# A change to a kernel

A Trainium2 kernel in raw Bass. Each change is traced through the code before it is run; then its result is given, and at the end why.

## The inputs

The reference program's inputs, by name, type and shape:

~~~text
x: float32 [16, 128, 512]
ctx_2048: float32 [16, 128, 512]
L0_attn_gamma: float32 [512]
L0_attn_Wq: float32 [512, 2048]
L0_attn_Wkv: float32 [512, 256]
L0_attn_Wo: float32 [2048, 512]
L0_xattn_w_in: float32 [384, 128]
L0_xattn_b_in: float32 [384]
L0_xattn_w_out: float32 [128, 128]
L0_xattn_b_out: float32 [128]
L0_xattn_w_ct: float32 [128, 128]
L0_xattn_b_ct: float32 [128]
L0_ffn_gate_w: float32 [2816, 512]
L0_ffn_down_w: float32 [512, 1408]
L0_ffn_gate_norm_w: float32 [512]
L0_ffn_down_norm_w: float32 [1408]
~~~

## The kernel

This version passes the check below. Parts that the changes do not touch are left out, as marked.

~~~python
import numpy as np
from contextlib import ExitStack
import concourse.bass as bass
from concourse import mybir
F32 = mybir.dt.float32
F32R = mybir.dt.float32r
BF16 = mybir.dt.bfloat16
ALU = mybir.AluOpType
ACT = mybir.ActivationFunctionType
AX = mybir.AxisListType
P = 128
B = 16
D = 512
KD = D // P
EPS = 1e-5
BIG = 1e30
H = 16
DH = 128
NG = 2
G = B // NG
HG = 4
U = H // HG
F = 1408
KF = F // P
def done(i, per, n, start=0):
    return i * per + n + 1 + start
def free(i, per, n):
    return i * per + n + 1
NQ = H * DH
PIECES = [(0, i * F, (i + 1) * F) for i in range(2 * KD)] + [(1, a * D, min(a + 3, KF) * D) for a in range(0, KF, 3)]
# ... lines 31 to 34 left out
def load_piece(sp, dram, n, to):
    i, lo, hi = PIECES[n]
    if i == 0:
        k, at = divmod(lo, 2 * F)
        return sp.dma_start(to[:, 0:hi - lo], dram["gateT"][k * P:(k + 1) * P, at:at + hi - lo])
    src = dram["downT"][lo // D * P:hi // D * P, :].rearrange("(k p) n -> p k n", p=P)
    return sp.dma_start(to[:, 0:hi - lo].rearrange("p (k n) -> p k n", n=D), src)
def norm_scales(nc, t, again, ctx):
    pool_done = ctx.enter_context(nc.semaphore("pool_done"))
    dve_done = ctx.enter_context(nc.semaphore("dve_done"))
    mv_done = ctx.enter_context(nc.semaphore("mv_done"))
    mean, var = t["mv"][:, :, 0], t["mv"][:, :, 1]
    half = t["half"][:, 0:1].to_broadcast([P, B])
    def gpsimd_part(pool):
        pool.wait_ge(dve_done, 1)
        pool.tensor_tensor(t["r1"][:, :], t["ve"][:, :], half, ALU.pow).then_inc(pool_done, 1)
        if again:
            pool.wait_ge(dve_done, 4)
            pool.tensor_tensor(t["r2"][:, :], t["ve"][:, :], half, ALU.pow).then_inc(pool_done, 1)
    def vector_part(dve, meanwhile=(lambda: None, lambda: None)):
# ... lines 55 to 57 left out
        dve.tensor_scalar(t["ve"][:, :], var, EPS, None, ALU.add).then_inc(dve_done, 1)
        meanwhile[0]()
        dve.wait_ge(pool_done, 1)
        if again:
            dve.tensor_tensor(t["r2"][:, :], t["r1"][:, :], t["r1"][:, :], ALU.mult).then_inc(dve_done, 1)
            dve.wait_ge(dve_done, 2)
            dve.tensor_tensor(t["r3"][:, :], t["r2"][:, :], var, ALU.mult).then_inc(dve_done, 1)
            dve.wait_ge(dve_done, 3)
            dve.tensor_scalar(t["ve"][:, :], t["r3"][:, :], EPS, None, ALU.add).then_inc(dve_done, 1)
            meanwhile[1]()
            dve.wait_ge(pool_done, 2)
            dve.tensor_tensor(t["scale"][:, :], t["r1"][:, :], t["r2"][:, :], ALU.mult).then_inc(dve_done, 1)
            dve.wait_ge(dve_done, 5)
        else:
            dve.tensor_copy(t["scale"][:, :], t["r1"][:, :]).then_inc(dve_done, 1)
            dve.wait_ge(dve_done, 2)
# ... lines 74 to 156 stand in the diff
    PAIRS = H // 2
# ... lines 158 to 163 stand in the diff
            return ctx.enter_context(nc.sbuf_tensor(f"a_{name}", shape, dt))
        def sem(name):
            return ctx.enter_context(nc.semaphore(f"a_{name}"))
        def bank(name):
            return ctx.enter_context(nc.psum_tensor(name, [P, 512], F32))
# ... lines 169 to 171 left out
        Yb = [bank(f"Yb{i}") for i in range(2)]
        xh = sb("xh", [P, NG, D], F32)
        xTh = sb("xTh", [P, KD, TK], F32R)
        xTl = sb("xTl", [P, KD, TK], F32R)
# ... lines 176 to 180 left out
        ql = [sb(f"ql{i}", [P, HG, TK], F32R) for i in range(2)]
        rot = [sb(f"rot{i}", [P, 512], F32) for i in range(2)]
        turned = sb("turned", [P, 512], F32)
        rmax = sb("rmax", [P, 16], F32)
# ... lines 185 to 196 stand in the diff
        xT_hi, v_hi = sem("xT_hi"), sem("v_hi")
        rot_parts, rot_ready, qh_ready, ql_ready = sem("rot_parts"), sem("rot_ready"), sem("qh_ready"), sem("ql_ready")
        s_full, s_shifted = sem("s_full"), sem("s_shifted")
        rmax_ready, mparts_ready, negm_ready = sem("rmax_ready"), sem("mparts_ready"), sem("negm_ready")
# ... lines 201 to 207 stand in the diff
            return not isinstance(g, int) or 0 <= g < G
        def before(g, s, k):
            return (g, s - k) if s >= k else (g - 1, s - k + STEPS)
# ... lines 211 to 221 left out
        def pairs_at(g, par, s):
            own = [(g, par, s + 3)] if s + 3 < PAIRS else []
# ... lines 224 to 232 stand in the diff
        def rbuf(par, r):
            return rot[(par * ROTS + r) % 2]
# ... lines 235 to 242 left out
        @block.tensor
        def _(pe):
            pe.sem_inc(s_shifted, SH0)
# ... lines 246 to 251 stand in the diff
                    for k in range(KD):
                        mm = pe.transpose(qbank(par, j)[:, k * P:(k + 1) * P], xh[:, j, k * P:(k + 1) * P], t["ident"][:, :])
                    mm.then_inc(q_full, 1)
            def project(out, w_hi, w_lo):
                for k in range(KD):
                    pe.matmul(out, w_hi(k), xTh[:, k, :], start=(k == 0), stop=False)
                    pe.matmul(out, w_hi(k), xTl[:, k, :], start=False, stop=False)
# ... lines 259 to 285 stand in the diff
                cols = slice(j * P, (j + 1) * P)
                pe.matmul(out, t["ident_b"][:, :], t["causal"][:, None, :].to_broadcast([P, HG, P]),
                          start=True, stop=False)
                pe.matmul(out, kh[par][:, cols], qh[u % 2][:, :, cols], start=False, stop=False)
# ... lines 290 to 295 stand in the diff
            def values(g, par, s):
                cols = slice(s % NG * P, (s % NG + 1) * P)
                pe.wait_ge(pl_ready, done(g, STEPS, s))
                pe.wait_ge(oN_ready, free(g, STEPS, s))
                pe.wait_ge(rl_ready, free(g, STEPS, s))
                pe.matmul(Lb[:, :], t["onesR"][:, :], ph[:, :], start=True, stop=False)
                pe.matmul(Lb[:, :], t["onesR"][:, :], pl[:, :], start=False, stop=True)
                pe.matmul(Ob[:, :], vh[par][:, cols], ph[:, :], start=True, stop=False)
                pe.matmul(Ob[:, :], vh[par][:, cols], pl[:, :], start=False, stop=False)
# ... lines 305 to 315 stand in the diff
                if real(pg):
                    shift(pg, ps)
# ... lines 318 to 323 left out
                late = s == STEPS - 3
                if real(pg) and not late:
# ... lines 326 to 333 stand in the diff
                if s == STEPS - 3 and real(g + 1):
                    keys_values(g + 1, 1 - par)
            groups(pe, step)
        @block.scalar
        def _(act):
# ... lines 339 to 344 stand in the diff
                act.activation(pr[:, :], Sb[s % 2][:, :], ACT.Exp, scale=DH ** -0.5).then_inc(pr_ready, 1)
                act.wait_ge(pr_ready, done(g, STEPS, s, PR0))
                act.activation(ph[:, :], pr[:, :], ACT.Copy).then_inc(ph_ready, 1)
            def reciprocals(g, s):
# ... lines 349 to 351 left out
                act.wait_ge(oN_ready, free(g, STEPS, s))
                act.activation(rl[:, :], Lb[:, :], ACT.Exp, scale=-1.0).then_inc(rl_ready, 1)
            def rotated_high(g, par, r):
                act.wait_ge(rot_ready, done(g, ROTS, r))
# ... lines 356 to 361 stand in the diff
                    for j in range(NG):
                        act.wait_ge(q_full, done(g + 1, USES, j))
                        act.activation(xTh[:, :, j * P:(j + 1) * P],
                                       qbank(1 - par, j)[:, :].rearrange("p (k c) -> p k c", k=KD), ACT.Copy).then_inc(xT_hi, 1)
                if s == STEPS - 2 and real(g + 1):
                    act.wait_ge(rot_parts, done(g + 1, 2 * ROTS + 1, 2))
                    act.activation(vh[1 - par][:, :], qbank(1 - par, KV)[:, TK:2 * TK], ACT.Copy).then_inc(v_hi, 1)
# ... lines 369 to 376 stand in the diff
                    act.activation(w_stage[:, 0:hi - lo], w_stage[:, 0:hi - lo], ACT.Abs,
                                   accum_out=t["w_part"][:, n:n + 1]).then_inc(w_summed, 1)
# ... lines 379 to 401 stand in the diff
                    pool.tensor_tensor(
                        Dg[0:32, :].rearrange("p (c i) -> p c i", i=32),
                        t["ident"][0:32, None, 0:32].to_broadcast([32, 16, 32]),
# ... lines 405 to 412 stand in the diff
            dve.sem_inc(q_free, QF0)
# ... lines 414 to 419 stand in the diff
                bank = qbank(par, n)
# ... lines 421 to 449 left out
            def normalise(g, s):
                dve.wait_ge(rl_ready, done(g, STEPS, s, RL0))
                dve.wait_ge(y_full, free(g, STEPS, s))
                dve.tensor_tensor(oN[:, s % 2, :], Ob[:, :], rl[:, :], ALU.mult).then_inc(oN_ready, 1)
            def add_to_x(g, s):
                dve.wait_ge(y_full, done(g, STEPS, s, Y0))
                if s >= NG:
                    dve.wait_ge(x_new, done(g, STEPS, s - NG, X0))
                xb = t["X"][:, bass.ds(g * NG + s % NG, 1), :].rearrange("p a d -> p (a d)")
                dve.tensor_tensor(xb, xb, Yb[s % 2][:, :], ALU.add).then_inc(x_new, 1)
            def statistics(group):
                dve.wait_ge(x_new, done(group, STEPS, STEPS - 1, X0))
# ... lines 462 to 468 stand in the diff
                if s == STEPS - 2 and real(g + 1):
                    dve.wait_ge(v_hi, done(g + 1, 1, 0))
                    dve.tensor_tensor(vl[1 - par][:, :], qbank(1 - par, KV)[:, TK:2 * TK], vh[1 - par][:, :].bitcast(F32),
                                      ALU.subtract).then_inc(q_free, 1)
# ... lines 473 to 499 stand in the diff
BAND = 64
TS = 64
NT = D // TS
PAIRS = XH // 2
WIN = 3 * TS
# ... lines 505 to 517 left out
def setup_cross(nc, t, dram):
    with ExitStack() as ctx:
        w_in = ctx.enter_context(nc.semaphore("w_in"))
        folded = ctx.enter_context(nc.semaphore("folded"))
        norm_gpsimd, norm_vector = norm_scales(nc, t, False, ctx)
# ... lines 523 to 525 left out
        block = ctx.enter_context(nc.Block())
        band = ctx.enter_context(nc.sbuf_tensor("band_f32", [P, 3 * 4 * TS], F32))
# ... lines 528 to 530 left out
        def _(act):
            act.dma_start(band[:, :], dram["band"]).then_inc(band_in, 16)
            act.wait_ge(band_in, 16)
            act.activation(t["band"][:, :], band[:, :], ACT.Copy)
        @block.sync
        def _(sp):
            for name in names:
                sp.dma_start(t[name][:, :], dram[name]).then_inc(w_in, 16)
            sp.wait_ge(w_in, 16 * len(names))
        @block.tensor
        def _(pe):
            pe.wait_ge(w_in, 16 * len(names))
            pe.matmul(bv_out[:, 0:1], t["wout"][:, :], t["bv"][:, :], start=True, stop=True)
            pe.wait_ge(w_sized, 2)
            pe.matmul(bv_out[:, 2:4], t["ones"][:, :], w_size[:, :], start=True, stop=True).then_inc(folded, 1)
        @block.gpsimd
        def _(pool):
            norm_gpsimd(pool)
        @block.vector
        def _(dve):
            for i, first, last in ((0, 0, GATES), (1, GATES, len(PIECES))):
                dve.tensor_reduce(w_size[:, i:i + 1], t["w_part"][:, first:last], AX.X, ALU.add).then_inc(w_sized, 1)
            norm_vector(dve, (lambda: dve.memset(t["Vw"][1][:, :, :], 1.0),))
            dve.memset(t["Vw"][0][:, :, :], 1.0)
            dve.memset(t["mx"][:, :, :], 0.0)
            dve.wait_ge(w_in, 16 * len(names))
            dve.wait_ge(folded, 1)
            dve.tensor_tensor(t["bo"][:, :], bv_out[:, 0:1], t["bout"][:, :], ALU.add)
            for i in range(2):
                dve.tensor_scalar(w_mean[:, i:i + 1], bv_out[:, 2 + i:3 + i], 1.0 / (P * WIDTHS[i]), EPS, ALU.mult, ALU.max).then_inc(w_meant, 1)
            dve.wait_ge(w_meant, 2)
            dve.reciprocal(t["w_inv"][:, :], w_mean[:, :])
            dve.tensor_scalar(t["wf"][:, :], w_mean[:, :], 1.0 / 127.0, None, ALU.mult)
def real(b):
    return not isinstance(b, int) or 0 <= b < B
def cross(nc, t, dram):
    with ExitStack() as ctx:
        def sb(name, shape, dt):
            return ctx.enter_context(nc.sbuf_tensor(f"x_{name}", shape, dt))
        def sem(name):
            return ctx.enter_context(nc.semaphore(f"x_{name}"))
# ... lines 572 to 584 left out
        oN = sb("oN", [P, D], F32)
# ... lines 586 to 588 left out
        parts = {"q": nc.dram_tensor("q_parts", (3, P, D), BF16, kind="Internal").ap(),
                 "k": nc.dram_tensor("k_parts", (3, P, D), BF16, kind="Internal").ap()}
# ... lines 591 to 601 left out
        oU_scaled, oN_ready = sem("oU_scaled"), sem("oN_ready")
# ... lines 603 to 605 left out
        block = ctx.enter_context(nc.Block())
# ... lines 607 to 653 left out
            def project(b, half):
                wait(pe, x1_ready, b + 1)
                wait(pe, (q_rest, k_rest)[half], b)
                return pe.matmul(XY[:, half, :], t["wqk"][:, half * P:(half + 1) * P], x1[b % 2][:, :], start=True, stop=True)
# ... lines 658 to 776 left out
                pool.tensor_tensor(m3[half][:, 1, :], mr[half][:, :], t["ones"][0:32, 0:TS], ALU.mult).then_inc(m_mid, 1)
# ... lines 778 to 811 left out
            def keep(name, src, b, done_sem, read, runs, kept):
                wait(sp, read, runs * b)
                wait(sp, done_sem, b + 1)
                sp.dma_start(parts[name].rearrange("j p t -> p j t"), src[:, :, :]).then_inc(kept, 16)
# ... lines 816 to 849 left out
                dve.tensor_scalar(x1[b % 2][:, :], t["X"][:, b, :], t["scale"][:, b:b + 1], t["shift"][:, b:b + 1],
                                  ALU.mult, ALU.add).then_inc(x1_ready, 1)
# ... lines 852 to 903 left out
                            dve.scalar_tensor_tensor(out=t["X"][:, b - 3, :], in0=Ab[:, :], scalar=t["bct"][:, 0:1], in1=t["X"][:, b - 3, :],
                                                     op0=ALU.add, op1=ALU.add).then_inc(x_new, 1)
# ... lines 906 to 945 left out
        norm_gpsimd, norm_vector = norm_scales(nc, t, True, ctx)
        block = ctx.enter_context(nc.Block())
        @block.sync
        def _(sp):
            sp.dma_start(t["g1"][:, :], dram["g1"].rearrange("(a n) -> a n", a=1).to_broadcast([P, D])).then_inc(rows_in, 16)
            sp.dma_start(t["g2"][:, :], dram["g2"].rearrange("(a n) -> a n", a=1).to_broadcast([P, F])).then_inc(rows_in, 16)
            sp.wait_ge(rows_in, 32)
        @block.gpsimd
        def _(pool):
            norm_gpsimd(pool)
        @block.vector
        def _(dve):
            norm_vector(dve)
def ffn(nc, t, out):
    H0 = 2
    with ExitStack() as ctx:
        def sb(name, shape, dt):
            return ctx.enter_context(nc.sbuf_tensor(f"f_{name}", shape, dt))
        def sem(name):
            return ctx.enter_context(nc.semaphore(f"f_{name}"))
# ... lines 966 to 969 left out
        Yb = ctx.enter_context(nc.psum_tensor("Yf", [P, 512], F32))
# ... lines 971 to 998 left out
        y_full, x_done, out_done = sem("y_full"), sem("x_done"), sem("out_done")
        block = ctx.enter_context(nc.Block())
# ... lines 1001 to 1101 left out
                    pool.tensor_tensor(rms[:, :], hms[:, :], t["half"][:, :], ALU.pow).then_inc(rms_ready, 1)
# ... lines 1103 to 1113 left out
        def _(sp):
            with sp.Fori(0, B) as b:
                sp.wait_ge(x_done, b + 1)
                sp.dma_start(out[bass.ds(b, 1), :, :].rearrange("a t d -> t (a d)"),
                             t["X"][:, bass.ds(b, 1), :].rearrange("p a d -> p (a d)")).then_inc(out_done, 16)
            sp.wait_ge(out_done, 16 * B)
        @block.vector
        def _(dve):
# ... lines 1122 to 1127 left out
                dve.tensor_scalar(xn[:, :], row("X", b), t["scale"][:, bass.ds(b, 1)], t["shift"][:, bass.ds(b, 1)],
                                  ALU.mult, ALU.add).then_inc(xn_ready, 1)
# ... lines 1130 to 1152 left out
            def hidden(b, par, c):
                lo, hi = CHUNKS[c]
# ... lines 1155 to 1164 left out
            def hidden_maximum(b, c):
                lo, hi = CHUNKS[c]
# ... lines 1167 to 1222 left out
def program(nc, dram, out):
    with ExitStack() as ctx:
        def sb(name, shape, dt):
            return ctx.enter_context(nc.sbuf_tensor(name, shape, dt))
        t = {
            "X": sb("X", [P, B, D], F32),
            "ident": sb("ident", [P, P], F32), "ident_b": sb("ident_b", [P, P], BF16),
            "ones": sb("ones", [P, P], F32),
# ... lines 1231 to 1237 stand in the diff
        with ExitStack() as own:
            def sa(name, shape, dt):
                t[name] = own.enter_context(nc.sbuf_tensor(name, shape, dt))
            sa("cos", [P, P], F32)
            sa("onesR", [P, P], F32R)
            sa("Dg", [P, 512], F32R)
            sa("sinS", [P, P], F32)
# ... lines 1245 to 1255 stand in the diff
        t["gateQ"] = weights.enter_context(nc.sbuf_tensor("gateQ", [P, KD * 2 * F], BF16))
        t["downQ"] = weights.enter_context(nc.sbuf_tensor("downQ", [P, KF * D], BF16))
        t["wf"] = weights.enter_context(nc.sbuf_tensor("wf", [P, 2], F32))
        with ExitStack() as own:
            def sa(name, shape, dt):
                t[name] = own.enter_context(nc.sbuf_tensor(name, shape, dt))
# ... lines 1262 to 1273 left out
            t["Vw"] = [own.enter_context(nc.sbuf_tensor(f"Vw{i}", [P, NT, P], F32)) for i in range(2)]
# ... lines 1275 to 1278 left out
        with ExitStack() as own:
            def sa(name, shape, dt):
                t[name] = own.enter_context(nc.sbuf_tensor(name, shape, dt))
# ... lines 1282 to 1285 left out
def constants():
    inv = (1.0 / 10000.0 ** (np.arange(0, DH, 2, dtype=np.float32) / np.float32(DH))).astype(np.float32)
    angle = np.arange(P, dtype=np.float32)[None, :] * inv[:, None]
    cos, sin = np.cos(angle), np.sin(angle)
# ... lines 1290 to 1300 left out
def cross_layout(w_in, b_in, w_out, b_out, w_ct, b_ct):
    cols = (np.arange(XD)[:, None] + np.arange(XH)[None, :] * XD).reshape(-1)
    cols = np.concatenate([cols, P + cols])
    w_in, w_out = np.asarray(w_in), np.asarray(w_out)
    b_in, b_out, b_ct = np.asarray(b_in), np.asarray(b_out), np.asarray(b_ct)
    heads = np.array([[slot_of(p, hh) for p in range(PAIRS)] for hh in range(2)])
# ... lines 1307 to 1309 left out
    half = np.arange(P) // XD % 2
# ... lines 1311 to 1318 left out
def kernel(**inputs):
# ... lines 1320 to 1326 left out
    dram = {name[3:]: nc.dram_tensor(name, a.shape, mybir.dt.from_np(a.dtype), kind="ExternalInput").ap()
# ... lines 1328 to 1332 left out
~~~

## The check

Each version is built for the chip and then run in the instruction-level simulator with its race detector on. The run must end, and the outputs must be finite and agree with the reference within bounds. A version can fail by a data race, a semaphore race, a deadlock, NaN or inf, wrong values, a read of memory that it has not written, or a refusal by the build. The simulator fills memory that was never written with NaN and refuses most reads of bytes that still belong to an earlier tile.

## Change 1, to the kernel above

~~~diff
--- before.py
+++ after.py
@@ -74,83 +74,10 @@
         dve.scalar_tensor_tensor(out=t["shift"][:, :], in0=mean, scalar=-1.0, in1=t["scale"][:, :],
                                  op0=ALU.mult, op1=ALU.mult)
     return gpsimd_part, vector_part
-def setup_attention(nc, t, dram):
-    with ExitStack() as ctx:
-        def sem(name):
-            return ctx.enter_context(nc.semaphore(name))
-        QUARTER = B // 4
-        x_in = [sem(f"x_in{i}") for i in range(4)]
-        consts_in = sem("consts_in")
-        gamma_in = sem("gamma_in")
-        wq_in = [sem(f"wq_in{k}") for k in range(KD)]
-        wkv_in = sem("wkv_in")
-        hi_done = sem("hi_done")
-        const_set = sem("const_set")
-        stage = ctx.enter_context(nc.sbuf_tensor("stage", [P, KD * NQ], F32))
-        causal = ctx.enter_context(nc.sbuf_tensor("causal_f32", [P, P], F32))
-        wkv = ctx.enter_context(nc.sbuf_tensor("wkv", [P, KD, 2 * DH], F32))
-        stats_done = sem("stats_done")
-        norm_gpsimd, norm_vector = norm_scales(nc, t, True, ctx)
-        block = ctx.enter_context(nc.Block())
-        names = ("ident", "cos", "sinS")
-        @block.sync
-        def _(sp):
-            for i in range(4):
-                b = i * QUARTER
-                sp.dma_start(t["X"][:, b:b + QUARTER, :], dram["x"][b:b + QUARTER].rearrange("b t d -> t b d")).then_inc(x_in[i], 16)
-            for k in range(1, KD, 2):
-                sp.dma_start(stage[:, k * NQ:(k + 1) * NQ], dram["Wq"][k * P:(k + 1) * P, :]).then_inc(wq_in[k], 16)
-        @block.gpsimd
-        def _(pool):
-            with nc.allow_non_contiguous_dma(reason="512 numbers, once"):
-                pool.dma_start(t["gamma"][:, :], dram["gamma"].rearrange("(k p) -> p k", p=P)).then_inc(gamma_in, 16)
-            pool.dma_start(wkv[:, :, :], dram["Wkv"].rearrange("(k p) n -> p k n", p=P)).then_inc(wkv_in, 16)
-            for k in range(0, KD, 2):
-                pool.dma_start(stage[:, k * NQ:(k + 1) * NQ], dram["Wq"][k * P:(k + 1) * P, :]).then_inc(wq_in[k], 16)
-            for name in names:
-                pool.dma_start(t[name][:, :], dram[name]).then_inc(consts_in, 16)
-            pool.dma_start(causal[:, :], dram["causal"]).then_inc(consts_in, 16)
-            pool.memset(t["half"][:, :], -0.5).then_inc(const_set, 1)
-            pool.memset(t["Dg"][:, :].bitcast(F32), 0.0).then_inc(const_set, 1)
-            pool.wait_ge(const_set, 2)
-            norm_gpsimd(pool)
-        @block.scalar
-        def _(act):
-            act.wait_ge(gamma_in, 16)
-            act.wait_ge(wkv_in, 16)
-            for k in range(KD):
-                act.activation(t["WkvH"][:, k, :], wkv[:, k, :], ACT.Copy, scale=t["gamma"][:, k:k + 1]).then_inc(hi_done, 1)
-            for k in range(KD):
-                act.wait_ge(wq_in[k], 16)
-                act.activation(t["WqH"][:, k, :], stage[:, k * NQ:(k + 1) * NQ], ACT.Copy,
-                               scale=t["gamma"][:, k:k + 1]).then_inc(hi_done, 1)
-            act.wait_ge(consts_in, (len(names) + 1) * 16)
-            act.activation(t["ident_b"][:, :], t["ident"][:, :], ACT.Copy)
-            act.activation(t["causal"][:, :], causal[:, :], ACT.Copy)
-            act.dma_start(t["Wo"][:, :, :], dram["Wo"].rearrange("(h p) n -> p h n", p=P)).then_inc(t["wo_in"], 16)
-        @block.vector
-        def _(dve):
-            dve.memset(t["ones"][:, :], 1.0).then_inc(t["ones_set"], 1)
-            dve.wait_ge(t["ones_set"], 1)
-            dve.tensor_copy(t["onesR"][:, :], t["ones"][:, :])
-            dve.wait_ge(gamma_in, 16)
-            dve.wait_ge(wkv_in, 16)
-            for k in range(KD):
-                dve.wait_ge(hi_done, k + 1)
-                dve.scalar_tensor_tensor(out=t["WkvL"][:, k, :], in0=wkv[:, k, :], scalar=t["gamma"][:, k:k + 1],
-                                         in1=t["WkvH"][:, k, :].bitcast(F32), op0=ALU.mult, op1=ALU.subtract)
-            for b in range(B):
-                dve.wait_ge(x_in[b // QUARTER], 16)
-                dve.bn_stats(t["stats"][:, b, :], t["X"][:, b, :]).then_inc(stats_done, 1)
-            dve.wait_ge(stats_done, B)
-            def low_parts(first):
-                for k in (first, first + 1):
-                    dve.wait_ge(wq_in[k], 16)
-                    dve.wait_ge(hi_done, KD + k + 1)
-                    dve.scalar_tensor_tensor(out=t["WqL"][:, k, :], in0=stage[:, k * NQ:(k + 1) * NQ],
-                                             scalar=t["gamma"][:, k:k + 1], in1=t["WqH"][:, k, :].bitcast(F32),
-                                             op0=ALU.mult, op1=ALU.subtract)
-            norm_vector(dve, (lambda: low_parts(0), lambda: low_parts(2)))
+def plain_and_rounded(nc, ctx, name, shape):
+    with nc.sbuf_tensor(f"{name}_plain", shape, F32) as plain:
+        pass
+    return plain, ctx.enter_context(nc.sbuf_tensor(name, shape, F32R))
 def attention(nc, t, dram):
     STEPS = U * NG
     TK = NG * P
@@ -158,6 +85,8 @@
     KV = NG
     USES = NG + 1 + PAIRS
     ROTS = 1 + PAIRS
+    X_RUNS = ((0, NG), (NG, B // 2), (B // 2, B))
+    SUMMED_FIRST = len(PIECES) - STEPS
     QF0, QL0, SH0, PR0, OL0, RL0, ON0, Y0, X0, DG0 = 2, 2, 1, 2, 1, 1, 1, 2, 2, 1
     with ExitStack() as ctx:
         def sb(name, shape, dt):
@@ -185,12 +114,31 @@
         mparts = sb("mparts", [32, 4, 16], F32)
         negm = sb("negm", [32, 16], F32)
         Dg = t["Dg"]
-        pr = sb("pr", [P, 512], F32)
+        def two(name, shape):
+            return plain_and_rounded(nc, ctx, f"a_{name}", shape)
+        pr, pl = two("pr", [P, 512])
         ph = sb("ph", [P, 512], F32R)
-        pl = sb("pl", [P, 512], F32R)
         rl = sb("rl", [P, 512], F32)
-        oN = sb("oN", [P, 2, 512], F32)
+        oN, oL = two("oN", [P, 2, 512])
+        oH = sb("oH", [P, 2, 512], F32R)
+        causal = sb("causal", [P, P], F32)
         w_stage = sb("w_stage", [P, WIDEST], F32)
+        WqH, WqL, WkvH, WkvL = t["WqH"], t["WqL"], t["WkvH"], t["WkvL"]
+        Wq, Wkv = t["Wq"], t["Wkv"]
+        WoHp, WoH = zip(*(two(f"WoH{i}", [P, HG, D]) for i in range(2)))
+        WoLp, WoL = zip(*(two(f"WoL{i}", [P, HG, D]) for i in range(2)))
+        wo_parts = nc.dram_tensor("wo_parts", (U, 2, P, HG * D), F32, kind="Internal").ap()
+        x_in = [sem(f"x_in{i}") for i in range(len(X_RUNS))]
+        gamma_in, consts_in, masks_in = sem("gamma_in"), sem("consts_in"), sem("masks_in")
+        wkv_in, wq_in = sem("wkv_in"), [sem(f"wq_in{c}") for c in range(U)]
+        const_set, onesR_set, masks_ready = sem("const_set"), sem("onesR_set"), sem("masks_ready")
+        kv_high, kv_low = sem("kv_high"), sem("kv_low")
+        wq0_high, wq0_low = sem("wq0_high"), sem("wq0_low")
+        wq_scaled, wq_high, wq_low = sem("wq_scaled"), sem("wq_high"), sem("wq_low")
+        stats_done, mv_done, norm_step, pow_done = sem("stats_done"), sem("mv_done"), sem("norm_step"), sem("pow_done")
+        shift_done = sem("shift_done")
+        wo_raw, wo_in = [sem(f"wo_raw{i}") for i in range(2)], [sem(f"wo_in{i}") for i in range(2)]
+        wo_high, wo_low, wo_kept = sem("wo_high"), sem("wo_low"), [sem(f"wo_kept{u}") for u in range(U)]
         w_in, w_summed = sem("w_in"), sem("w_summed")
         xh_ready = sem("xh_ready")
         q_full, q_free = sem("q_full"), sem("q_free")
@@ -201,7 +149,7 @@
         dg_ready = sem("dg_ready")
         pr_ready, ph_ready, pl_ready, ol_full = sem("pr_ready"), sem("ph_ready"), sem("pl_ready"), sem("ol_full")
         lnl_ready, rl_ready = sem("lnl_ready"), sem("rl_ready")
-        oN_ready = sem("oN_ready")
+        oN_ready, oH_ready, oL_ready = sem("oN_ready"), sem("oH_ready"), sem("oL_ready")
         y_full, x_new = sem("y_full"), sem("x_new")
         block = ctx.enter_context(nc.Block())
         def real(g):
@@ -224,9 +172,10 @@
             following = {STEPS - 2: [0, 1], STEPS - 1: [2]}.get(s, [])
             return [p for p in own + [(g + 1, 1 - par, m) for m in following] if real(p[0])]
         def summed_at(g, s):
-            first = len(PIECES) // 2
-            if isinstance(g, int) and g in (0, G - 1) and s < first:
-                return [s + (first if g else 0)]
+            if isinstance(g, int) and g == 0 and 3 <= s < 3 + SUMMED_FIRST:
+                return [s - 3]
+            if isinstance(g, int) and g == G - 1:
+                return [SUMMED_FIRST + s]
             return []
         def qbank(par, n):
             return Qb[(par * USES + n) % 2]
@@ -246,6 +195,8 @@
             pe.sem_inc(ol_full, OL0)
             pe.sem_inc(y_full, Y0)
             def transposes(g, par):
+                if isinstance(g, int) and g == 0:
+                    pe.wait_ge(consts_in, 16 * 3)
                 for j in range(NG):
                     pe.wait_ge(xh_ready, done(g, NG, j))
                     pe.wait_ge(q_free, free(g, USES, j))
@@ -259,27 +210,36 @@
                     mm = pe.matmul(out, w_lo(k), xTh[:, k, :], start=False, stop=(k == KD - 1))
                 return mm
             def keys_values(g, par):
+                if isinstance(g, int) and g == 0:
+                    pe.wait_ge(kv_low, KD)
                 pe.wait_ge(q_free, done(g, USES, NG - 1, QF0))
                 bank = qbank(par, KV)
-                project(bank[:, 0:TK], lambda k: t["WkvH"][:, k, 0:DH], lambda k: t["WkvL"][:, k, 0:DH])
+                project(bank[:, 0:TK], lambda k: WkvH[:, k, 0:DH], lambda k: WkvL[:, k, 0:DH])
                 for j in range(NG):
                     out = bank[:, TK + j * P:TK + (j + 1) * P]
                     cols = slice(j * P, (j + 1) * P)
                     for k in range(KD):
-                        pe.matmul(out, xTh[:, k, cols], t["WkvH"][:, k, DH:], start=(k == 0), stop=False)
-                        pe.matmul(out, xTh[:, k, cols], t["WkvL"][:, k, DH:], start=False, stop=False)
-                        mm = pe.matmul(out, xTl[:, k, cols], t["WkvH"][:, k, DH:], start=False, stop=(k == KD - 1))
+                        pe.matmul(out, xTh[:, k, cols], WkvH[:, k, DH:], start=(k == 0), stop=False)
+                        pe.matmul(out, xTh[:, k, cols], WkvL[:, k, DH:], start=False, stop=False)
+                        mm = pe.matmul(out, xTl[:, k, cols], WkvH[:, k, DH:], start=False, stop=(k == KD - 1))
                 mm.then_inc(q_full, 1)
             def project_pair(g, par, m):
                 n = NG + 1 + m
+                if isinstance(g, int) and g == 0:
+                    if m < 2:
+                        pe.wait_ge(wq0_low, KD)
+                    else:
+                        pe.wait_ge(wq_low, m - 1)
                 pe.wait_ge(q_free, free(g, USES, n))
                 for i in range(2):
                     cols = slice((2 * m + i) * DH, (2 * m + i + 1) * DH)
-                    mm = project(qbank(par, n)[:, i * TK:(i + 1) * TK], lambda k: t["WqH"][:, k, cols],
-                                 lambda k: t["WqL"][:, k, cols])
+                    mm = project(qbank(par, n)[:, i * TK:(i + 1) * TK], lambda k: WqH[:, k, cols],
+                                 lambda k: WqL[:, k, cols])
                 mm.then_inc(q_full, 1)
             def scores(g, par, s):
                 u, j = divmod(s, NG)
+                if isinstance(g, int) and (g, s) == (0, 0):
+                    pe.wait_ge(masks_ready, 2)
                 pe.wait_ge(ql_ready, done(g, ROTS, 2 * u + 2, QL0))
                 pe.wait_ge(pr_ready, free(g, STEPS, s))
                 out = Sb[s % 2][:, :]
@@ -290,6 +250,8 @@
                 pe.matmul(out, kh[par][:, cols], ql[u % 2][:, :, cols], start=False, stop=False)
                 pe.matmul(out, kl[par][:, cols], qh[u % 2][:, :, cols], start=False, stop=True).then_inc(s_full, 1)
             def shift(g, s):
+                if isinstance(g, int) and (g, s) == (0, 0):
+                    pe.wait_ge(onesR_set, 1)
                 pe.wait_ge(dg_ready, done(g, STEPS, s, DG0))
                 pe.matmul(Sb[s % 2][:, :], t["onesR"][:, :], Dg[:, :],
                           start=False, stop=True, skip_group_check=True).then_inc(s_shifted, 1)
@@ -305,11 +267,17 @@
                 pe.matmul(Ob[:, :], vl[par][:, cols], ph[:, :], start=False, stop=True).then_inc(ol_full, 1)
             def out_projection(g, s):
                 u = s // NG
-                pe.wait_ge(oN_ready, done(g, STEPS, s, ON0))
+                pe.wait_ge(oL_ready, done(g, STEPS, s))
+                if isinstance(g, int) and g == 0:
+                    pe.wait_ge(wo_low, HG * (u + 1))
+                else:
+                    pe.wait_ge(wo_in[u % 2], (g - 1) * (32 * U // 2) + 32 * (u // 2 + 1))
                 pe.wait_ge(x_new, free(g, STEPS, s))
                 for i in range(HG):
-                    mm = pe.matmul(Yb[s % 2][:, :], oN[:, s % 2, i * P:(i + 1) * P], t["Wo"][:, HG * u + i, :],
-                                   start=(i == 0), stop=(i == HG - 1))
+                    high, low = oH[:, s % 2, i * P:(i + 1) * P], oL[:, s % 2, i * P:(i + 1) * P]
+                    pe.matmul(Yb[s % 2][:, :], high, WoH[u % 2][:, i, :], start=(i == 0), stop=False)
+                    pe.matmul(Yb[s % 2][:, :], high, WoL[u % 2][:, i, :], start=False, stop=False)
+                    mm = pe.matmul(Yb[s % 2][:, :], low, WoH[u % 2][:, i, :], start=False, stop=(i == HG - 1))
                 mm.then_inc(y_full, 1)
             def step(g, par, s):
                 pg, ps = before(g, s, 1)
@@ -326,8 +294,6 @@
                     values(pg, par if s >= 1 else 1 - par, ps)
                 og, os = before(g, s, 2)
                 if real(og):
-                    if isinstance(og, int) and (og, os) == (0, 0):
-                        pe.wait_ge(t["wo_in"], 16)
                     out_projection(og, os)
                 if real(pg) and late:
                     values(pg, par, ps)
@@ -339,6 +305,38 @@
             act.preload_act_table_set("natural_log_exp_and_others")
             act.sem_inc(pr_ready, PR0)
             act.sem_inc(rl_ready, RL0)
+            with nc.allow_non_contiguous_dma(reason="512 numbers, once"):
+                act.dma_start(t["gamma"][:, :], dram["gamma"].rearrange("(k p) -> p k", p=P)).then_inc(gamma_in, 16)
+            def key_weights_high():
+                act.wait_ge(gamma_in, 16)
+                act.wait_ge(wkv_in, 16)
+                for k in range(KD):
+                    act.activation(WkvH[:, k, :], Wkv[:, k, :], ACT.Copy,
+                                   scale=t["gamma"][:, k:k + 1]).then_inc(kv_high, 1)
+            def first_query_weights_high():
+                act.wait_ge(wq_in[0], 16)
+                for k in range(KD):
+                    act.activation(WqH[:, k, 0:D], Wq[:, k, 0:D], ACT.Copy,
+                                   scale=t["gamma"][:, k:k + 1]).then_inc(wq0_high, 1)
+            def query_weights_high(m):
+                act.wait_ge(wq_in[m // 2], 16)
+                cols = slice(m * TK, (m + 1) * TK)
+                for k in range(KD):
+                    act.activation(Wq[:, k, cols], Wq[:, k, cols], ACT.Copy,
+                                   scale=t["gamma"][:, k:k + 1]).then_inc(wq_scaled, 1)
+                act.wait_ge(wq_scaled, KD * (m - 1))
+                act.activation(WqH[:, :, cols], Wq[:, :, cols], ACT.Copy).then_inc(wq_high, 1)
+            def masks():
+                act.wait_ge(consts_in, 16 * 3)
+                act.wait_ge(masks_in, 16)
+                act.activation(t["ident_b"][:, :], t["ident"][:, :], ACT.Copy).then_inc(masks_ready, 1)
+                act.activation(t["causal"][:, :], causal[:, :], ACT.Copy).then_inc(masks_ready, 1)
+            def out_weights_high(u):
+                act.wait_ge(wo_raw[u % 2], 16 * (u // 2 + 1))
+                act.activation(WoH[u % 2][:, :, :], WoLp[u % 2][:, :, :], ACT.Copy).then_inc(wo_high, 1)
+            def outputs_high(g, s):
+                act.wait_ge(oN_ready, done(g, STEPS, s, ON0))
+                act.activation(oH[:, s % 2, :], oN[:, s % 2, :], ACT.Copy).then_inc(oH_ready, 1)
             def exponentials(g, s):
                 act.wait_ge(s_shifted, done(g, STEPS, s, SH0))
                 act.wait_ge(ol_full, free(g, STEPS, s))
@@ -356,6 +354,9 @@
                 act.activation(rot_dst(True, False, par, r), rbuf(par, r)[:, 0:rot_width(r)], ACT.Copy).then_inc(qh_ready, 1)
             def step(g, par, s):
                 pg, ps = before(g, s, 1)
+                first = isinstance(g, int) and g == 0
+                if isinstance(g, int) and (g, s) == (-1, 0):
+                    key_weights_high()
                 if real(pg):
                     exponentials(pg, ps)
                 if s == STEPS - 3 and real(g + 1):
@@ -369,8 +370,24 @@
                     rotated_high(g + 1, 1 - par, 0)
                 if real(pg):
                     reciprocals(pg, ps)
+                if isinstance(g, int) and (g, s) == (-1, STEPS - 3):
+                    first_query_weights_high()
+                    query_weights_high(2)
+                    masks()
+                    query_weights_high(3)
+                if isinstance(g, int) and (g, s) == (-1, STEPS - 2):
+                    query_weights_high(4)
                 for pair_g, pair_par, m in pairs_at(g, par, s):
                     rotated_high(pair_g, pair_par, 1 + m)
+                if isinstance(g, int) and (g, s) == (-1, STEPS - 1):
+                    query_weights_high(5)
+                    query_weights_high(6)
+                if first and s == 0:
+                    query_weights_high(7)
+                if first and s in (1, 2, 5, 6):
+                    out_weights_high((0, 1, 2, 3)[(1, 2, 5, 6).index(s)])
+                if real(pg):
+                    outputs_high(pg, ps)
                 for n in summed_at(g, s):
                     i, lo, hi = PIECES[n]
                     act.wait_ge(w_in, 16 * (n + 1))
@@ -379,23 +396,126 @@
             groups(act, step)
         @block.sync
         def _(sp):
-            for n in range(len(PIECES)):
+            def rows(i):
+                lo, hi = X_RUNS[i]
+                sp.dma_start(t["X"][:, lo:hi, :], dram["x"][lo:hi].rearrange("b t d -> t b d")).then_inc(x_in[i], 16)
+            def query_weights(c):
+                sp.dma_start(Wq[:, :, c * D:(c + 1) * D],
+                             dram["Wq"][:, c * D:(c + 1) * D].rearrange("(k p) n -> p k n", p=P)).then_inc(wq_in[c], 16)
+            def out_weights(u):
+                sp.dma_start(WoLp[u % 2][:, :, :],
+                             dram["Wo"][u * HG * P:(u + 1) * HG * P, :].rearrange("(h p) n -> p h n", p=P)).then_inc(wo_raw[u % 2], 16)
+            def keep(u):
+                sp.wait_ge(wo_low, HG * (u + 1))
+                for part, src in ((0, WoHp), (1, WoLp)):
+                    sp.dma_start(wo_parts[u, part], src[u % 2][:, :, :].rearrange("p h n -> p (h n)")).then_inc(wo_kept[u], 16)
+            def slot_free(g, u):
+                sp.wait_ge(y_full, done(g, STEPS, NG * u + NG - 1, Y0))
+            def parts_of(u):
+                for part, dst in ((0, WoHp), (1, WoLp)):
+                    sp.dma_start(dst[u % 2][:, :, :].rearrange("p h n -> p (h n)"), wo_parts[u, part]).then_inc(wo_in[u % 2], 16)
+            def summed(n):
                 if n > 0:
                     sp.wait_ge(w_summed, n)
                 load_piece(sp, dram, n, w_stage).then_inc(w_in, 16)
+            def reload(g, u):
+                slot_free(g, u)
+                parts_of((u + 2) % U)
+            rows(0)
+            sp.dma_start(Wkv[:, :, :], dram["Wkv"].rearrange("(k p) n -> p k n", p=P)).then_inc(wkv_in, 16)
+            for name in ("ident", "cos", "sinS"):
+                sp.dma_start(t[name][:, :], dram[name]).then_inc(consts_in, 16)
+            query_weights(0)
+            sp.dma_start(causal[:, :], dram["causal"]).then_inc(masks_in, 16)
+            query_weights(1)
+            rows(1)
+            query_weights(2)
+            query_weights(3)
+            rows(2)
+            out_weights(0)
+            out_weights(1)
+            keep(0)
+            summed(0)
+            keep(1)
+            slot_free(0, 0)
+            sp.wait_ge(wo_kept[0], 32)
+            out_weights(2)
+            summed(1)
+            summed(2)
+            slot_free(0, 1)
+            sp.wait_ge(wo_kept[1], 32)
+            out_weights(3)
+            summed(3)
+            keep(2)
+            slot_free(0, 2)
+            sp.wait_ge(wo_kept[2], 32)
+            parts_of(0)
+            summed(4)
+            keep(3)
+            slot_free(0, 3)
+            sp.wait_ge(wo_kept[3], 32)
+            parts_of(1)
+            with sp.Fori(0, (G - 2) // 2) as i:
+                for c in (1, 2):
+                    for u in range(U):
+                        reload(i * 2 + c, u)
+            for n in range(5, 9):
+                summed(n)
+            reload(G - 1, 0)
+            summed(9)
+            summed(10)
+            reload(G - 1, 1)
+            summed(11)
         @block.gpsimd
         def _(pool):
+            pool.memset(t["half"][:, :], -0.5).then_inc(const_set, 1)
+            pool.memset(Dg[:, :].bitcast(F32), 0.0).then_inc(const_set, 1)
+            pool.wait_ge(const_set, 2)
             pool.sem_inc(dg_ready, DG0)
             pool.sem_inc(ql_ready, QL0)
+            def power(i, n):
+                lo, hi = X_RUNS[i]
+                pool.wait_ge(norm_step, 5 * i + (1, 4)[n])
+                pool.tensor_tensor(t[("r1", "r2")[n]][:, lo:hi], t["ve"][:, lo:hi], t["half"][:, 0:1].to_broadcast([P, hi - lo]),
+                                   ALU.pow).then_inc(pow_done, 1)
+            def query_weights_low(m):
+                pool.wait_ge(wq_high, m - 1)
+                cols = slice(m * TK, (m + 1) * TK)
+                pool.tensor_tensor(WqL[:, :, cols], Wq[:, :, cols], WqH[:, :, cols].bitcast(F32),
+                                   ALU.subtract).then_inc(wq_low, 1)
+            def out_weights_low(u, heads):
+                for i in heads:
+                    pool.wait_ge(wo_high, u + 1)
+                    pool.tensor_tensor(WoL[u % 2][:, i, :], WoLp[u % 2][:, i, :], WoH[u % 2][:, i, :].bitcast(F32),
+                                       ALU.subtract).then_inc(wo_low, 1)
+            def outputs_low(g, s):
+                pool.wait_ge(oH_ready, done(g, STEPS, s))
+                pool.tensor_tensor(oL[:, s % 2, :], oN[:, s % 2, :], oH[:, s % 2, :].bitcast(F32), ALU.subtract).then_inc(oL_ready, 1)
             def rotated_low(g, par, r):
                 pool.wait_ge(qh_ready, done(g, ROTS, r))
                 pool.tensor_tensor(rot_dst(False, True, par, r), rbuf(par, r)[:, 0:rot_width(r)],
                                    rot_dst(True, False, par, r).bitcast(F32), ALU.subtract).then_inc(ql_ready, 1)
             def step(g, par, s):
+                og, os = before(g, s, 2)
+                if real(og):
+                    outputs_low(og, os)
+                first = isinstance(g, int) and g == 0
+                if isinstance(g, int) and (g, s) == (-1, 0):
+                    power(0, 0)
+                    power(0, 1)
+                if isinstance(g, int) and (g, s) == (-1, STEPS - 3):
+                    power(1, 0)
+                    query_weights_low(2)
+                if first and s in (4, STEPS - 2):
+                    out_weights_low(1 if s == 4 else 2, (2, 3))
+                if first and s == 2:
+                    out_weights_low(0, (2, 3))
                 pg, ps = before(g, s, 1)
                 if real(pg):
                     pool.wait_ge(ph_ready, done(pg, STEPS, ps))
                     pool.tensor_tensor(pl[:, :], pr[:, :], ph[:, :].bitcast(F32), ALU.subtract).then_inc(pl_ready, 1)
+                if first and s == STEPS - 1:
+                    out_weights_low(3, (0, 1))
                 if real(g):
                     pool.wait_ge(negm_ready, done(g, STEPS, s))
                     pool.wait_ge(s_shifted, free(g, STEPS, s))
@@ -405,8 +525,28 @@
                         negm[:, :, None].to_broadcast([32, 16, 32]), ALU.mult).then_inc(dg_ready, 1)
                 if s == STEPS - 2 and real(g + 1):
                     rotated_low(g + 1, 1 - par, 0)
+                if isinstance(g, int) and (g, s) == (-1, STEPS - 2):
+                    query_weights_low(3)
                 for pair_g, pair_par, m in pairs_at(g, par, s):
                     rotated_low(pair_g, pair_par, 1 + m)
+                if isinstance(g, int) and (g, s) == (-1, STEPS - 1):
+                    power(1, 1)
+                    query_weights_low(4)
+                if first and s == 0:
+                    query_weights_low(5)
+                    query_weights_low(6)
+                if first and s == 1:
+                    query_weights_low(7)
+                    out_weights_low(0, (0, 1))
+                if first and s == 3:
+                    out_weights_low(1, (0, 1))
+                    power(2, 0)
+                if first and s == 4:
+                    power(2, 1)
+                if first and s == STEPS - 3:
+                    out_weights_low(2, (0, 1))
+                if first and s == STEPS - 1:
+                    out_weights_low(3, (2, 3))
             groups(pool, step)
         @block.vector
         def _(dve):
@@ -414,6 +554,50 @@
             dve.sem_inc(oN_ready, ON0)
             dve.sem_inc(x_new, X0)
             half = P // 2
+            dve.memset(t["ones"][:, :], 1.0).then_inc(t["ones_set"], 1)
+            dve.wait_ge(t["ones_set"], 1)
+            dve.tensor_copy(t["onesR"][:, :], t["ones"][:, :]).then_inc(onesR_set, 1)
+            def row_statistics(i, lo, hi):
+                dve.wait_ge(x_in[i], 16)
+                for b in range(lo, hi):
+                    dve.bn_stats(t["stats"][:, b, :], t["X"][:, b, :]).then_inc(stats_done, 1)
+            def norm(i, n):
+                lo, hi = X_RUNS[i]
+                mean, var = t["mv"][:, lo:hi, 0], t["mv"][:, lo:hi, 1]
+                ve, r1, r2, r3 = (t[name][:, lo:hi] for name in ("ve", "r1", "r2", "r3"))
+                at = 5 * i
+                if n == 0:
+                    dve.wait_ge(stats_done, hi)
+                    for b in range(lo, hi):
+                        dve.bn_aggr(t["mv"][:, b, :], t["stats"][:, b, :]).then_inc(mv_done, 1)
+                    dve.wait_ge(mv_done, hi)
+                    dve.tensor_scalar(ve, var, EPS, None, ALU.add).then_inc(norm_step, 1)
+                elif n == 1:
+                    dve.wait_ge(pow_done, 2 * i + 1)
+                    dve.tensor_tensor(r2, r1, r1, ALU.mult).then_inc(norm_step, 1)
+                    dve.wait_ge(norm_step, at + 2)
+                    dve.tensor_tensor(r3, r2, var, ALU.mult).then_inc(norm_step, 1)
+                    dve.wait_ge(norm_step, at + 3)
+                    dve.tensor_scalar(ve, r3, EPS, None, ALU.add).then_inc(norm_step, 1)
+                else:
+                    dve.wait_ge(pow_done, 2 * i + 2)
+                    dve.tensor_tensor(t["scale"][:, lo:hi], r1, r2, ALU.mult).then_inc(norm_step, 1)
+                    dve.wait_ge(norm_step, at + 5)
+                    dve.scalar_tensor_tensor(out=t["shift"][:, lo:hi], in0=mean, scalar=-1.0, in1=t["scale"][:, lo:hi],
+                                             op0=ALU.mult, op1=ALU.mult).then_inc(shift_done, 1)
+            def key_weights_low():
+                dve.wait_ge(gamma_in, 16)
+                dve.wait_ge(wkv_in, 16)
+                for k in range(KD):
+                    dve.wait_ge(kv_high, k + 1)
+                    dve.scalar_tensor_tensor(out=WkvL[:, k, :], in0=Wkv[:, k, :], scalar=t["gamma"][:, k:k + 1],
+                                             in1=WkvH[:, k, :].bitcast(F32), op0=ALU.mult, op1=ALU.subtract).then_inc(kv_low, 1)
+            def first_query_weights_low():
+                dve.wait_ge(wq_in[0], 16)
+                for k in range(KD):
+                    dve.wait_ge(wq0_high, k + 1)
+                    dve.scalar_tensor_tensor(out=WqL[:, k, 0:D], in0=Wq[:, k, 0:D], scalar=t["gamma"][:, k:k + 1],
+                                             in1=WqH[:, k, 0:D].bitcast(F32), op0=ALU.mult, op1=ALU.subtract).then_inc(wq0_low, 1)
             def rotate(g, par, r):
                 n = KV + r
                 width = rot_width(r)
@@ -462,7 +646,14 @@
                 for b in range(group * NG, (group + 1) * NG):
                     dve.bn_stats(t["stats"][:, b, :], t["X"][:, b, :])
             def step(g, par, s):
+                if isinstance(g, int) and (g, s) == (-1, 0):
+                    row_statistics(0, *X_RUNS[0])
+                    norm(0, 0)
+                    norm(0, 1)
+                    norm(0, 2)
                 if s == STEPS - 2 and real(g + 1):
+                    if isinstance(g, int) and g == -1:
+                        dve.wait_ge(consts_in, 16 * 3)
                     rotate(g + 1, 1 - par, 0)
                 if real(g):
                     maxima(g, s)
@@ -473,27 +664,53 @@
                 pg, ps = before(g, s, 3)
                 if real(pg):
                     add_to_x(pg, ps)
+                if isinstance(g, int) and (g, s) == (0, 4):
+                    norm(2, 1)
                 if s == STEPS - 3 and real(g + 1):
                     for j in range(NG):
                         dve.wait_ge(xT_hi, done(g + 1, NG, j))
                         cols = slice(j * P, (j + 1) * P)
                         dve.tensor_tensor(xTl[:, :, cols], qbank(1 - par, j)[:, :].rearrange("p (k c) -> p k c", k=KD),
                                           xTh[:, :, cols].bitcast(F32), ALU.subtract).then_inc(q_free, 1)
+                if isinstance(g, int) and (g, s) == (-1, STEPS - 3):
+                    first_query_weights_low()
+                    row_statistics(1, *X_RUNS[1])
+                    norm(1, 0)
                 for pair_g, pair_par, m in pairs_at(g, par, s):
                     rotate(pair_g, pair_par, 1 + m)
                 pg, ps = before(g, s, 1)
                 if real(pg):
                     normalise(pg, ps)
+                if isinstance(g, int) and (g, s) == (-1, STEPS - 1):
+                    norm(1, 1)
+                if isinstance(g, int) and g == 0:
+                    if s < 3:
+                        lo = X_RUNS[2][0]
+                        row_statistics(2, lo + 3 * s, min(lo + 3 * s + 3, B))
+                    if s == 0:
+                        norm(1, 2)
+                    if s == 2:
+                        norm(2, 0)
+                    if s == STEPS - 3:
+                        norm(2, 2)
+                    if s == STEPS - 1:
+                        dve.wait_ge(shift_done, 3)
                 if isinstance(g, int) and g == G - 1 and s < G - 1:
                     statistics(s)
                 if isinstance(g, int) and g == G and s == 3:
                     statistics(G - 1)
                 if s == STEPS - 4 and real(g + 1):
+                    if isinstance(g, int) and g == -1:
+                        dve.wait_ge(shift_done, 1)
+                    if isinstance(g, int) and g == 0:
+                        dve.wait_ge(shift_done, 2)
                     for j in range(NG):
                         b = (g + 1) * NG + j
                         row = t["X"][:, bass.ds(b, 1), :].rearrange("p a d -> p (a d)")
                         dve.tensor_scalar(xh[:, j, :], row, t["scale"][:, bass.ds(b, 1)], t["shift"][:, bass.ds(b, 1)],
                                           ALU.mult, ALU.add).then_inc(xh_ready, 1)
+                    if isinstance(g, int) and g == -1:
+                        key_weights_low()
             groups(dve, step)
 XH = 8
 XD = P // XH
@@ -1231,7 +1448,6 @@
             "half": sb("half", [P, 1], F32), "w_part": sb("w_part", [P, len(PIECES)], F32),
             "stats": sb("stats", [P, B, 6], F32), "mv": sb("mv", [P, B, 2], F32),
         }
-        t["wo_in"] = ctx.enter_context(nc.semaphore("wo_in"))
         t["ones_set"] = ctx.enter_context(nc.semaphore("ones_set"))
         for name in ("ve", "r1", "r2", "r3", "scale", "shift"):
             t[name] = sb(name, [P, B], F32)
@@ -1245,11 +1461,9 @@
             sa("causal", [P, P], BF16)
             sa("gamma", [P, KD], F32)
             sa("WqH", [P, KD, NQ], F32R)
-            sa("WqL", [P, KD, NQ], F32R)
+            t["Wq"], t["WqL"] = plain_and_rounded(nc, own, "WqL", [P, KD, NQ])
             sa("WkvH", [P, KD, 2 * DH], F32R)
-            sa("WkvL", [P, KD, 2 * DH], F32R)
-            sa("Wo", [P, H, D], F32)
-            setup_attention(nc, t, dram)
+            t["Wkv"], t["WkvL"] = plain_and_rounded(nc, own, "WkvL", [P, KD, 2 * DH])
             attention(nc, t, dram)
         weights = ctx.enter_context(ExitStack())
         t["w_inv"] = weights.enter_context(nc.sbuf_tensor("w_inv", [P, 2], F32))
~~~

### Trace

1. Hunks in order.
- `setup_attention` goes; `plain_and_rounded` gives an F32 and an F32R name, the first released before the second is taken.
- `X_RUNS` = (0,2),(2,8),(8,16); `SUMMED_FIRST` = 12-8 = 4.
- `attention` gains `oH`, F32 `causal`, two `WoH`/`WoL` slots, DRAM `wo_parts` and about 36 semaphores; `pr`/`pl`, `oN`/`oL`, `Wq`/`WqL`, `Wkv`/`WkvL` share bytes.
- PE: first-use waits and a three-product out projection. Scalar: high parts. Sync: loads, keeps, reloads. Pool: powers and low parts. Vector: statistics, norms and low parts.
- `program`: resident `Wo` and `t["wo_in"]` go.

2. Space, bytes per partition. `program`: about 35,040 (X 32,768). `own`: 512+512+2048+512+256+16+32,768+32,768+4096+4096 = 77,584. Attention: xh/xTh/xTl 12,288; k and v parts, taken as 8192; qh, ql 16,384; rot 4096; turned 2048; small maxima 384; pr, ph, rl 6144; oN, oH 8192; causal 512; w_stage 6144; Wo slots 32,768: 88,952 + 8192 - 8192 needs checking. The terms are 12,288+8192+16,384 = 36,864; +6528 = 43,392; +6144+8192 = 57,728; +512+6144+32,768 = 97,152.

3. Correction: the 88,952 is wrong and 97,152 stands. The total is about 209,776 against 208 KiB = 212,992 (the Trainium skill's SBUF page gives about 208 KiB usable). It fits by about 3 KiB, with the k/v/q shapes in the left-out lines estimated.

4. Does `pr` overwrite `pl` too soon? `exponentials` waits `ol_full >= g*8+s+1`; with OL0 = 1 that means `values(s-1)` has finished. Its last matmul carries the increment, and the tensor page has matmuls complete in order. Pool subtracts in place only after `ph_ready`. Closed by `act.wait_ge(ol_full, free(g, STEPS, s))`.

5. `oN`/`oL`, slot s%2. `normalise` waits `y_full >= g*8+s+1`, which with Y0 = 2 means projection s-2 is done. Scalar reads `oN` after `oN_ready`, Pool overwrites after `oH_ready`, PE waits `oL_ready`. `oH` is covered by the same `y_full` through `oN_ready`.

6. Norm counts. Run 0: `norm_step` 1, power, 2, 3, 4, power, 5. Pool waits 5i+1 and 5i+4: 1,4; 6,9; 11,14. Vector waits `pow_done` 1,2; 3,4; 5,6. Placement: norm(1,0) at (-1,5), power(1,0) the same step; norm(1,1) and power(1,1) at (-1,7); norm(1,2) at (0,0). Run 2: norm(2,0) at (0,2), power at (0,3), norm(2,1) and power(2,1) at (0,4), norm(2,2) at (0,5). Run 2 statistics cover 8-10, 11-13, 14-15. Rows 2,3 are read at (0,4) after `shift_done` 2, rows 8 up after the wait for 3 at (0,7). No cycle.

7. Query weights. Pair m owns columns m*256, chunk m//2. `wq_scaled` waits 4(m-1); `wq_high`, `wq_low` reach m-1. PE uses m=2 at (-1,7), made by Pool at (-1,5); m=3 at (0,0), made at (-1,6); m=4 at (0,1), made at (-1,7); m=5 at (0,2) and m=6 at (0,3), made at (0,0); m=7 at (0,4), made at (0,1). Each precedes its use. Pairs 0 and 1 wait `wq0_low` 4. In-place subtraction follows the high part's semaphore for each k.

8. Constants. PE waits `consts_in` 48 (three DMAs, full total), `masks_ready` 2, `onesR_set`. Vector waits 48 before cos/sinS. Pool reads `ident` for `Dg` with no such wait of its own; `negm_ready` comes from Vector after its wait, so it is ordered.

9. Output weights, group 0. u=0: high (0,1), low (0,1) and (0,2), so `wo_low` is 4 before projection (0,0) at PE step (0,2). u=1: high (0,2), low (0,3) and early (0,4): 8 before projection (0,2). u=2: low at (0,5) and early (0,6): 12. u=3: both halves at (0,7): 16. Sync overwrites slot 0 after `slot_free(0,0)` (`y_full >= 4`, projections 0 and 1) and `wo_kept[0] >= 32`; slot 1 after `y_full >= 6` and `wo_kept[1]`.

10. Can sync and scalar block each other? Scalar (0,3) needs piece 0, issued after `wo_low` 4. Scalar (0,4) needs piece 1, issued after `wo_low` 8 (Pool early in (0,4)) and projection (0,1) at PE (0,3). Scalar (0,5) needs raw weights 2, then piece 2. Scalar (0,6) needs raw weights 3, issued after projection (0,3) at PE (0,5), then piece 3. None of these providers needs the blocked scalar instruction.

11. Tail. Piece 4 is loaded in group 0 and used at (7,0). Piece 5 at (7,1) needs sync past `reload(6,3)`, so projection (6,7) at PE (7,1). That needs Pool's `outputs_low(6,7)`, fed by scalar (7,0), and scalar's earlier work in (7,1); the sum is last in the step. Pieces 9 and 11 follow reloads freed at PE (7,3) and (7,5). All 12 pieces match 4 + 8 sums.

12. Reload counts. Each `parts_of` adds 32 to its slot's semaphore; (g,u) is load (g-1)*2 + u//2 + 1, as PE waits. Groups 1 to 6 reload u=2,3,0,1 in turn, group 7 only 2 and 3. A slot's next load follows `slot_free`, so two loads cannot mix in one count. DRAM reads follow `wo_kept` waits for all four u.

13. Does group 0 keep its wait inside the dynamic loop? `groups` is left out, but the sync `Fori` suggests g = 2i+1 there. Projections (0,6) and (0,7) would then carry a non-integer g, skip `wo_low`, and wait `wo_in[1] >= (0-1)*64+64 = 0`, which holds nothing. The remaining order is `oL_ready >= 7`: Pool increments it in `outputs_low(0,6)` at (1,0), after `out_weights_low(3, (2, 3))` at the end of (0,7). The GPSIMD page has completion needing all eight cores, each working FIFO, so the later increment implies the earlier writes landed. `WoH` is ordered through `wo_high`. Values are right; the expression passes through -64 on the way to 0, which stays a small risk.

14. Operand legality. Pool touches only SBUF. Projection operands are all F32R, first written under their rounded names by Scalar and Pool; reloads through the plain names copy those same rounded bits, F32 to F32, with no cast. Output is 512 columns, one bank, start at i=0 and stop on the last low product; dropping low times low costs little accuracy. The shared address rests on the immediate release and equal-size allocation.

15. Forecast: no certain fault. The riskiest access is PE's read of `WoL[1]` for u=3 in group 0; it is closed by `pe.wait_ge(oL_ready, done(g, STEPS, s))`. What is left is the tight space and the unseen `groups`. The version is expected to pass.

Verdict before the run: it passes the check (chance of passing: 77 in 100).

### Result

The version read memory that it had not written, or went out of bounds.

~~~text
RuntimeError: Attempt to read data for sbuf tensor a_WoH0_plain (id: 62) accessed memory that's potentially conflicting with
  - a_WoH0 (line 80, 
~~~

## Trying a fix

The message, cut after `line 80,`, refuses a read through `a_WoH0_plain`, id 62, of bytes of `a_WoH0`; line 80 lies in `plain_and_rounded`. `out_weights_high(0)` writes `WoH[0]`, never `WoHp[0]`. `keep(0)` waits for `wo_low`, then its pair `(0, WoHp), (1, WoLp)` sends the bytes out under the plain names. `WoLp` repeats the slip, being last written as `WoL`; `parts_of` reverses it, storing plain names that PE reads as `WoH` and `WoL`. Step 14 excused this by equal bits. A repair must have each read use the name of the last write. Reloading raw `Wo` into `WoLp` and splitting again each group reuses the safe order of group 0.

~~~diff
--- before.py
+++ after.py
@@ -126,7 +126,6 @@
         WqH, WqL, WkvH, WkvL = t["WqH"], t["WqL"], t["WkvH"], t["WkvL"]
         Wq, Wkv = t["Wq"], t["Wkv"]
-        WoHp, WoH = zip(*(two(f"WoH{i}", [P, HG, D]) for i in range(2)))
+        WoH = [sb(f"WoH{i}", [P, HG, D], F32R) for i in range(2)]
         WoLp, WoL = zip(*(two(f"WoL{i}", [P, HG, D]) for i in range(2)))
-        wo_parts = nc.dram_tensor("wo_parts", (U, 2, P, HG * D), F32, kind="Internal").ap()
         x_in = [sem(f"x_in{i}") for i in range(len(X_RUNS))]
         gamma_in, consts_in, masks_in = sem("gamma_in"), sem("consts_in"), sem("masks_in")
@@ -138,6 +137,6 @@
         stats_done, mv_done, norm_step, pow_done = sem("stats_done"), sem("mv_done"), sem("norm_step"), sem("pow_done")
         shift_done = sem("shift_done")
-        wo_raw, wo_in = [sem(f"wo_raw{i}") for i in range(2)], [sem(f"wo_in{i}") for i in range(2)]
-        wo_high, wo_low, wo_kept = sem("wo_high"), sem("wo_low"), [sem(f"wo_kept{u}") for u in range(U)]
+        wo_raw = [sem(f"wo_raw{i}") for i in range(2)]
+        wo_high, wo_low = sem("wo_high"), sem("wo_low")
         w_in, w_summed = sem("w_in"), sem("w_summed")
         xh_ready = sem("xh_ready")
@@ -269,8 +268,5 @@
                 u = s // NG
                 pe.wait_ge(oL_ready, done(g, STEPS, s))
-                if isinstance(g, int) and g == 0:
-                    pe.wait_ge(wo_low, HG * (u + 1))
-                else:
-                    pe.wait_ge(wo_in[u % 2], (g - 1) * (32 * U // 2) + 32 * (u // 2 + 1))
+                pe.wait_ge(wo_low, g * (HG * U) + HG * (u + 1))
                 pe.wait_ge(x_new, free(g, STEPS, s))
                 for i in range(HG):
@@ -332,6 +328,6 @@
                 act.activation(t["ident_b"][:, :], t["ident"][:, :], ACT.Copy).then_inc(masks_ready, 1)
                 act.activation(t["causal"][:, :], causal[:, :], ACT.Copy).then_inc(masks_ready, 1)
-            def out_weights_high(u):
-                act.wait_ge(wo_raw[u % 2], 16 * (u // 2 + 1))
+            def out_weights_high(g, u):
+                act.wait_ge(wo_raw[u % 2], g * (16 * U // 2) + 16 * (u // 2 + 1))
                 act.activation(WoH[u % 2][:, :, :], WoLp[u % 2][:, :, :], ACT.Copy).then_inc(wo_high, 1)
             def outputs_high(g, s):
@@ -385,6 +381,6 @@
                 if first and s == 0:
                     query_weights_high(7)
-                if first and s in (1, 2, 5, 6):
-                    out_weights_high((0, 1, 2, 3)[(1, 2, 5, 6).index(s)])
+                if real(g) and s in (1, 2, 5, 6):
+                    out_weights_high(g, (0, 1, 2, 3)[(1, 2, 5, 6).index(s)])
                 if real(pg):
                     outputs_high(pg, ps)
@@ -406,13 +402,6 @@
                 sp.dma_start(WoLp[u % 2][:, :, :],
                              dram["Wo"][u * HG * P:(u + 1) * HG * P, :].rearrange("(h p) n -> p h n", p=P)).then_inc(wo_raw[u % 2], 16)
-            def keep(u):
-                sp.wait_ge(wo_low, HG * (u + 1))
-                for part, src in ((0, WoHp), (1, WoLp)):
-                    sp.dma_start(wo_parts[u, part], src[u % 2][:, :, :].rearrange("p h n -> p (h n)")).then_inc(wo_kept[u], 16)
             def slot_free(g, u):
                 sp.wait_ge(y_full, done(g, STEPS, NG * u + NG - 1, Y0))
-            def parts_of(u):
-                for part, dst in ((0, WoHp), (1, WoLp)):
-                    sp.dma_start(dst[u % 2][:, :, :].rearrange("p h n -> p (h n)"), wo_parts[u, part]).then_inc(wo_in[u % 2], 16)
             def summed(n):
                 if n > 0:
@@ -421,5 +410,5 @@
             def reload(g, u):
                 slot_free(g, u)
-                parts_of((u + 2) % U)
+                out_weights((u + 2) % U)
             rows(0)
             sp.dma_start(Wkv[:, :, :], dram["Wkv"].rearrange("(k p) n -> p k n", p=P)).then_inc(wkv_in, 16)
@@ -435,25 +424,13 @@
             out_weights(0)
             out_weights(1)
-            keep(0)
             summed(0)
-            keep(1)
-            slot_free(0, 0)
-            sp.wait_ge(wo_kept[0], 32)
-            out_weights(2)
+            reload(0, 0)
             summed(1)
             summed(2)
-            slot_free(0, 1)
-            sp.wait_ge(wo_kept[1], 32)
-            out_weights(3)
+            reload(0, 1)
             summed(3)
-            keep(2)
-            slot_free(0, 2)
-            sp.wait_ge(wo_kept[2], 32)
-            parts_of(0)
+            reload(0, 2)
             summed(4)
-            keep(3)
-            slot_free(0, 3)
-            sp.wait_ge(wo_kept[3], 32)
-            parts_of(1)
+            reload(0, 3)
             with sp.Fori(0, (G - 2) // 2) as i:
                 for c in (1, 2):
@@ -484,7 +461,7 @@
                 pool.tensor_tensor(WqL[:, :, cols], Wq[:, :, cols], WqH[:, :, cols].bitcast(F32),
                                    ALU.subtract).then_inc(wq_low, 1)
-            def out_weights_low(u, heads):
+            def out_weights_low(g, u, heads):
                 for i in heads:
-                    pool.wait_ge(wo_high, u + 1)
+                    pool.wait_ge(wo_high, done(g, U, u))
                     pool.tensor_tensor(WoL[u % 2][:, i, :], WoLp[u % 2][:, i, :], WoH[u % 2][:, i, :].bitcast(F32),
                                        ALU.subtract).then_inc(wo_low, 1)
@@ -507,14 +484,14 @@
                     power(1, 0)
                     query_weights_low(2)
-                if first and s in (4, STEPS - 2):
-                    out_weights_low(1 if s == 4 else 2, (2, 3))
-                if first and s == 2:
-                    out_weights_low(0, (2, 3))
+                if real(g) and s in (4, STEPS - 2):
+                    out_weights_low(g, 1 if s == 4 else 2, (2, 3))
+                if real(g) and s == 2:
+                    out_weights_low(g, 0, (2, 3))
                 pg, ps = before(g, s, 1)
                 if real(pg):
                     pool.wait_ge(ph_ready, done(pg, STEPS, ps))
                     pool.tensor_tensor(pl[:, :], pr[:, :], ph[:, :].bitcast(F32), ALU.subtract).then_inc(pl_ready, 1)
-                if first and s == STEPS - 1:
-                    out_weights_low(3, (0, 1))
+                if real(g) and s == STEPS - 1:
+                    out_weights_low(g, 3, (0, 1))
                 if real(g):
                     pool.wait_ge(negm_ready, done(g, STEPS, s))
@@ -538,14 +515,16 @@
                 if first and s == 1:
                     query_weights_low(7)
-                    out_weights_low(0, (0, 1))
+                if real(g) and s == 1:
+                    out_weights_low(g, 0, (0, 1))
+                if real(g) and s == 3:
+                    out_weights_low(g, 1, (0, 1))
                 if first and s == 3:
-                    out_weights_low(1, (0, 1))
                     power(2, 0)
                 if first and s == 4:
                     power(2, 1)
-                if first and s == STEPS - 3:
-                    out_weights_low(2, (0, 1))
-                if first and s == STEPS - 1:
-                    out_weights_low(3, (2, 3))
+                if real(g) and s == STEPS - 3:
+                    out_weights_low(g, 2, (0, 1))
+                if real(g) and s == STEPS - 1:
+                    out_weights_low(g, 3, (2, 3))
             groups(pool, step)
         @block.vector
~~~

`WoH` now has one name, and each `WoLp` load is read before Pool rewrites those bytes as `WoL`, so no read follows a write under the other name. The new waits count 32 per group on each `wo_raw`, 4 on `wo_high` and 16 on `wo_low`; `y_full` frees a slot before its load. SBUF space is unchanged. The remaining risk is the left-out `groups`, a wait cycle in later groups, or a fault that the stop hid. Chance of passing: 77 in 100.

The patched version passed the check.

The run confirms that with one name for `WoH` and a fresh split in every group the check is met; the patched version was not run on a chip. The patch cures the fault and gives up the saved split in `wo_parts`: Scalar and Pool now redo it for all 8 groups.

## Why change 1 failed

The rule comes from the message and the check's text: most reads of bytes under one tensor's name are refused when another tensor on the same bytes was the last to write them. Before the change `sa("Wo", [P, H, D], F32)` was one tensor with one name, loaded once and never saved.

By the code these reads would not harm a chip (not run): `wo_low` orders the saves after the writes, `wo_in` orders PE's reads after the reloads, and F32 copies move the already rounded bits.

The trace in hindsight. Step 14 went wrong in what it concluded from two statements that hold for the bits and the address: "reloads through the plain names copy those same rounded bits" and "The shared address rests on the immediate release". It assumed that equal bytes at one address make either name readable, and looked only at the first writer under the rounded name. Steps 9 and 12 visited the saves and reloads but tested only their ordering.

Step 4's pair is different: `pr` is written as `pr` before each read as `pr`, and `pl` likewise, and the patched version passes with that pair untouched. Step 15 was wrong to find no certain fault, and it named the wrong riskiest access; its `oL_ready` argument concerned ordering alone. The corrected space sum of step 3 (with its estimated shapes), the `norm_step`, `wq_low` and `wo_in` counts and the -64+64 = 0 wait recount correctly.

To carry over. When a change lays two named tensors on the same bytes, list for each read the name of the last writer, DMA saves and reloads included; correct ordering and identical bits do not satisfy this checker.
